# Layer-norm per-row statistics (variance, and the negative mean over the standard deviation) moved from the vector engine to the scalar engine for the steady-state slots

A Trainium2 kernel in raw Bass, reviewed for correctness before it was run.

## The reference

~~~python
import numpy as np
import jax
import jax.numpy as jnp
def _softmax(x, axis=-1):
    return jax.nn.softmax(x, axis=axis)
def _gelu(x):
    return jax.nn.gelu(x, approximate=True)
def _silu(x):
    return jax.nn.silu(x)
def _sigmoid(x):
    return jax.nn.sigmoid(x)
def _layernorm(x, axis=-1, eps=1e-05):
    m = jnp.mean(x, axis=axis, keepdims=True)
    v = jnp.var(x, axis=axis, keepdims=True)
    return (x - m) / jnp.sqrt(v + eps)
def _scatter_add(tgt, idx, src, axis=0):
    return tgt.at[idx].add(src)
def _segment_sum(src, seg, n):
    return jax.ops.segment_sum(src, seg, n)
kernel_name = 'mk_xattn_seq_d1_seqx_r2_0a0028'
def setup_inputs(seed: int=0):
    np.random.seed(seed)
    _w = jnp.asarray
    def _rec_inputs():
        import jax
        import jax.numpy as jnp
        _rk = jax.random.key(seed)
        x = -0.0002928 + 1 * jax.random.normal(jax.random.fold_in(_rk, 1), (16, 512, 512), jnp.float32)
        _lenS = 512 - jax.random.randint(jax.random.fold_in(_rk, 7), (16,), 0, max(1, 512 // 4) + 1, jnp.int32)
        _lenS2 = 77 - jax.random.randint(jax.random.fold_in(_rk, 8), (16,), 0, max(1, 77 // 4) + 1, jnp.int32)
        _ctx_1024P = jax.random.normal(jax.random.fold_in(_rk, 11), (16, 16, 512), jnp.float32)
        _ctx_1024c = jax.random.dirichlet(jax.random.fold_in(_rk, 511), 0.3 * jnp.ones((16,), jnp.float32), (16, 77))
        _ctx_1024t = jnp.einsum('bsk,bkd->bsd', _ctx_1024c, _ctx_1024P)
        _ctx_1024t = _ctx_1024t * jax.lax.rsqrt(jnp.mean(jnp.square(_ctx_1024t)) + 1e-12) * 0.953939
        ctx_1024 = -1.39393e-06 + 0.999914 * (_ctx_1024t + 0.3 * jax.random.normal(jax.random.fold_in(_rk, 611), (16, 77, 512), jnp.float32))
        return (x, ctx_1024)
    x, ctx_1024 = _rec_inputs()
    def _L0_xattn_setup():
        import jax, jax.numpy as jnp
        import numpy as np
        D_MODEL = 512
        NUM_HEADS = 16
        D_K = D_MODEL // NUM_HEADS
        def _layer_norm(x, gamma, beta, eps=1e-05):
            mu = jnp.mean(x, axis=-1, keepdims=True)
            var = jnp.mean(jnp.square(x - mu), axis=-1, keepdims=True)
            return (x - mu) * jax.lax.rsqrt(var + eps) * gamma + beta
        key = jax.random.key(seed)
        ks = jax.random.split(key, 12)
        B, S = (2, 1024)
        s = 1.0 / np.sqrt(D_MODEL)
        inp = {'query': jax.random.normal(ks[0], (B, S, D_MODEL), jnp.float32), 'key': jax.random.normal(ks[1], (B, S, D_MODEL), jnp.float32), 'value': jax.random.normal(ks[2], (B, S, D_MODEL), jnp.float32), 'Wq': jax.random.normal(ks[3], (D_MODEL, D_MODEL), jnp.float32) * s, 'bq': jnp.zeros((D_MODEL,), jnp.float32), 'Wk': jax.random.normal(ks[4], (D_MODEL, D_MODEL), jnp.float32) * s, 'bk': jnp.zeros((D_MODEL,), jnp.float32), 'Wv': jax.random.normal(ks[5], (D_MODEL, D_MODEL), jnp.float32) * s, 'bv': jnp.zeros((D_MODEL,), jnp.float32), 'Wo': jax.random.normal(ks[6], (D_MODEL, D_MODEL), jnp.float32) * s, 'bo': jnp.zeros((D_MODEL,), jnp.float32), 'ln_gamma': jnp.ones((D_MODEL,), jnp.float32), 'ln_beta': jnp.zeros((D_MODEL,), jnp.float32)}
        return inp
    _L0_xattn_all = _L0_xattn_setup()
    _L0_xattn_in = {k: v for k, v in _L0_xattn_all.items() if k in ('Wq', 'bq', 'Wk', 'bk', 'Wv', 'bv', 'Wo', 'bo', 'ln_gamma', 'ln_beta')}
    del _L0_xattn_all
    return {'x': x, 'ctx_1024': ctx_1024, 'L0_xattn_Wq': _L0_xattn_in['Wq'], 'L0_xattn_bq': _L0_xattn_in['bq'], 'L0_xattn_Wk': _L0_xattn_in['Wk'], 'L0_xattn_bk': _L0_xattn_in['bk'], 'L0_xattn_Wv': _L0_xattn_in['Wv'], 'L0_xattn_bv': _L0_xattn_in['bv'], 'L0_xattn_Wo': _L0_xattn_in['Wo'], 'L0_xattn_bo': _L0_xattn_in['bo'], 'L0_xattn_ln_gamma': _L0_xattn_in['ln_gamma'], 'L0_xattn_ln_beta': _L0_xattn_in['ln_beta']}
def reference(x, ctx_1024, L0_xattn_Wq, L0_xattn_bq, L0_xattn_Wk, L0_xattn_bk, L0_xattn_Wv, L0_xattn_bv, L0_xattn_Wo, L0_xattn_bo, L0_xattn_ln_gamma, L0_xattn_ln_beta):
    import jax
    import jax.numpy as jnp
    def _L0_xattn_ref(query, key, value, Wq, bq, Wk, bk, Wv, bv, Wo, bo, ln_gamma, ln_beta):
        import jax, jax.numpy as jnp
        import numpy as np
        D_MODEL = 512
        NUM_HEADS = 16
        D_K = D_MODEL // NUM_HEADS
        def _layer_norm(x, gamma, beta, eps=1e-05):
            mu = jnp.mean(x, axis=-1, keepdims=True)
            var = jnp.mean(jnp.square(x - mu), axis=-1, keepdims=True)
            return (x - mu) * jax.lax.rsqrt(var + eps) * gamma + beta
        B, S, _ = query.shape
        def split_heads(x):
            return x.reshape(B, -1, NUM_HEADS, D_K).transpose(0, 2, 1, 3)
        Q = split_heads(query @ Wq + bq)
        K = split_heads(key @ Wk + bk)
        V = split_heads(value @ Wv + bv)
        scores = jnp.einsum('bhqd,bhkd->bhqk', Q, K) / np.sqrt(D_K).astype(np.float32)
        attn = jax.nn.softmax(scores, axis=-1)
        ctx = jnp.einsum('bhqk,bhkd->bhqd', attn, V)
        ctx = ctx.transpose(0, 2, 1, 3).reshape(B, S, D_MODEL)
        out = ctx @ Wo + bo
        return _layer_norm(out + query, ln_gamma, ln_beta)
    x = _L0_xattn_ref(x, ctx_1024, ctx_1024, L0_xattn_Wq, L0_xattn_bq, L0_xattn_Wk, L0_xattn_bk, L0_xattn_Wv, L0_xattn_bv, L0_xattn_Wo, L0_xattn_bo, L0_xattn_ln_gamma, L0_xattn_ln_beta)
    return x
_drawn_inputs = setup_inputs
def setup_inputs(seed=0):
    import zlib
    import numpy as np
    out = dict(_drawn_inputs(seed))
    spreads = {'L0_xattn_bq': (0.0, 0.397),
     'L0_xattn_bk': (0.0, 0.8),
     'L0_xattn_bv': (0.0, 0.1),
     'L0_xattn_bo': (0.0, 0.1),
     'L0_xattn_ln_gamma': (1.0, 0.2),
     'L0_xattn_ln_beta': (0.0, 0.1)}
    factors = {}
    for name, (base, spread) in spreads.items():
        noise = np.random.default_rng([zlib.crc32(name.encode()), seed]).standard_normal(out[name].shape)
        drawn = base * np.exp(spread * noise) if base else spread * noise
        out[name] = jnp.asarray(drawn.astype(out[name].dtype))
    for name, factor in factors.items():
        out[name] = (out[name] * factor).astype(out[name].dtype)
    return out
~~~

## The kernel before

This version passed the check below.

Parts that the change does not touch are left out, as marked.

~~~python
from contextlib import ExitStack
import concourse.bass as bass
from concourse import mybir
F32 = mybir.dt.float32
F32R = mybir.dt.float32r
ALU = mybir.AluOpType
ACT = mybir.ActivationFunctionType
AX_X = mybir.AxisListType.X
P = 128
D = 512
KC = D // P
DK = 32
HC = P // DK
NCH = D // P
HALF = 2 * HC
KP = 3 * DK
PAIR = 2 * NCH
EPS = 1e-5
LAG_SPLIT = -5
LAG_LOAD_X = -6
LAG_SCORE = 3
LAG_PV = 4
LAG_OUT = 8
LAG_NORM = 9
LAG_NORMALIZE = 10
LAG_SCALE = 11
LAG_STORE = 11
WO_SLOTS = (6, 7)
V_FIRST = 4
V_SLOTS = (0, 1, 2, 3, 4, 5)
class Slot:
# ... lines 32 to 39 left out
    def is_first(self):
        return isinstance(self.u, int) and PAIR * self.u + self.k == 0
def at_least(engine, sem, value):
    if not isinstance(value, int) or value > 0:
        engine.wait_ge(sem, value)
def all_at_least(engine, *waits):
    for _, value in waits:
        if not isinstance(value, int):
            engine.compute_val(value)
    for sem, value in waits:
        at_least(engine, sem, value)
def v_tiles(B, S2):
# ... lines 52 to 59 left out
def project_context(nc, a, keep, kh_dram, kl_dram, v_dram, B, S2):
    NK = B * S2
    NT = 3
# ... lines 63 to 66 left out
    PK = 2 * NT
    CX = 3
# ... lines 69 to 71 left out
    with ExitStack() as ctx:
        def sb(name, shape, dt):
            return ctx.enter_context(nc.sbuf_tensor(name, shape, dt))
        def sem(name):
            return ctx.enter_context(nc.semaphore(name))
# ... lines 77 to 83 left out
        pk = [ctx.enter_context(nc.psum_tensor(f"pk{i}", [P, D], F32)) for i in range(PK)]
        pv = [ctx.enter_context(nc.psum_tensor(f"pvv{i}", [P, D], F32)) for i in range(2)]
# ... lines 86 to 97 left out
        with nc.Block() as block:
            @block.sync
            def _(sp):
                def load_xt(n):
                    if n >= 2:
                        sp.wait_ge(xh_ready, n - 1)
                        sp.wait_ge(xl_ready, n - 1)
                    sp.dma_start(xt[:, n % 2, :], a["x_t"][0, P * n:P * (n + 1), :]).then_inc(xt_in[n % 2], 16)
                def by_chunk(w):
# ... lines 107 to 113 left out
                sp.dma_start(bk_col[:], a["bk"]).then_inc(biases_in, 16)
                sp.dma_start(keep["bq_col"][:], a["bq"]).then_inc(keep["bq_in"], 16)
                sp.dma_start(bv_row[:], a["bv"].partition_broadcast(P)).then_inc(biases_in, 16)
                sp.dma_start(w_raw[1][:], by_chunk(a["Wv"])).then_inc(wv_in, 16)
# ... lines 118 to 130 left out
                for i in range(2):
                    sp.wait_ge(k_stored[i], 16 * KC)
                sp.wait_ge(keep["kb0_zeroed"], 1)
                src = kh_dram.rearrange("(c j d) (b k) -> b j d c k", j=HC, d=DK, k=S2)[0]
                for j in range(HC):
                    sp.dma_start(keep["kb0"][DK * j:DK * (j + 1), :, S2 * j:S2 * (j + 1)].bitcast(F32),
                                 src[j]).then_inc(keep["kb_in"][0], 16)
                for i, (r, n) in enumerate(tiles_v):
                    sp.wait_ge(v_out, i + 1)
                    sp.dma_start(v_dram[r:r + n, :], y[0:n, i % 4, :]).then_inc(v_stored[i % 4], 16)
            @block.scalar
            def _(act):
# ... lines 143 to 145 left out
                def k_high(i):
# ... lines 147 to 150 left out
                    nc.scalar.activation(kth[:, c % 2, lo:hi], pk[i % PK][:, 0:hi - lo], ACT.Identity,
                                         bias=bk_col[:, c:c + 1]).then_inc(k_high_out, 1)
                def x_high(n):
                    act.wait_ge(xt_in[n % 2], 16 * (n // 2 + 1))
                    nc.scalar.copy(xh[:, 0, n, :], xt[:, n % 2, :]).then_inc(xh_ready, 1)
                for kc in range(KC):
                    act.wait_ge(wk_in[kc], 16)
# ... lines 158 to 177 left out
            def _(dve):
# ... lines 179 to 191 left out
                    low(i)
                dve.wait_ge(biases_in, 32)
                for i in range(PK):
                    k_low(i)
                for kc in range(KC):
                    low(3 * KC + kc)
                for i in range(PK, 2 * PK):
                    k_low(i)
                for i, (r, n) in enumerate(tiles_v):
                    dve.wait_ge(v_summed, i + 1)
                    if i >= 4:
                        dve.wait_ge(v_stored[i % 4], 16 * (i // 4))
                    nc.vector.tensor_tensor(y[0:n, i % 4, :], pv[i % 2][0:n, :], bv_row[0:n, :],
                                            ALU.add).then_inc(v_out, 1)
            @block.gpsimd
            def _(pool):
                nc.gpsimd.memset(keep["kb0"][:].bitcast(F32), 0.0).then_inc(keep["kb0_zeroed"], 1)
                nc.gpsimd.memset(keep["minus_half"][:], -0.5)
                sel = keep["sel"]
                nc.gpsimd.memset(sel[:], 0.0).then_inc(sel_ready, 1)
                for b in range(KP // DK):
                    pool.wait_ge(sel_ready, b + 1)
                    nc.gpsimd.affine_select(out=sel[:], in_=sel[:], compare_op=ALU.not_equal, fill=1.0, base=-DK * b,
                                            pattern=[[-1, DK]], channel_multiplier=1).then_inc(sel_ready, 1)
                def x_low(n):
                    pool.wait_ge(xh_ready, n + 1)
                    nc.gpsimd.tensor_tensor(xl[:, 0, n, :], xt[:, n % 2, :], xh[:, 0, n, :].bitcast(F32),
                                            ALU.subtract).then_inc(xl_ready, 1)
                x_low(0)
                x_low(1)
                for i, (raw, hi, lo) in enumerate(second):
                    pool.wait_ge(q_high, i + 1)
                    nc.gpsimd.tensor_tensor(lo, raw, hi.bitcast(F32), ALU.subtract).then_inc(q_low, 1)
                x_low(2)
                x_low(3)
            @block.tensor
            def _(pe):
# ... lines 229 to 247 left out
                for i, (r, m) in enumerate(tiles_v):
                    if i >= 2:
                        pe.wait_ge(v_out, i - 1)
                    v_products(nc, keep, pv[i % 2], cx1, r, m).then_inc(v_summed, 1)
def attend(nc, a, keep, kh_dram, kl_dram, v_dram, out, B, S, S2):
    NG = B * NCH
    QT = S // P
    NM = B * QT
    NS = NM - QT
    assert QT == NCH and B % 2 == 0
    SCALE = float(DK) ** -0.5
    QI = 3 * DK
    KR = QI + 1
    QB = S // DK
    wqh, wql, woh, wol, bq_col = (keep[n] for n in ("wqh", "wql", "woh", "wol", "bq_col"))
    xt, xh, xl, y, sel, minus_half, bv_row = (
        keep[n] for n in ("xt", "xh", "xl", "y", "sel", "minus_half", "bv_row"))
    ch, cl = keep["ch"], keep["cl"]
    xt_in, xh_ready, xl_ready, v_stored, v_summed, v_out = (
        keep[n] for n in ("xt_in", "xh_ready", "xl_ready", "v_stored", "v_summed", "v_out"))
    tiles_v = v_tiles(B, S2)
    VT = len(tiles_v)
# ... lines 270 to 273 left out
    with ExitStack() as ctx:
        def sb(name, shape, dt):
            return ctx.enter_context(nc.sbuf_tensor(name, shape, dt))
        def psum(name):
            return ctx.enter_context(nc.psum_tensor(name, [P, 512], F32))
        def sem(name):
            return ctx.enter_context(nc.semaphore(name))
        qh, ql = (sb(n, [P, 2, 2, S], F32R) for n in ("qh", "ql"))
        z = sb("z", [P, 2, HC, 2, S], F32R)
        ks = sb("ks", [P, 2, NCH * HC, S2], F32R)
        kb = [keep["kb0"], sb("kb1", [P, NCH, HC * S2], F32R)]
        vb = sb("vb", [P, 2, D], F32)
        nm, nmt = sb("nm", [P, QT, DK], F32), sb("nmt", [P, 2, QT, DK], F32)
        prob = sb("prob", [P, 2, HC, S], F32)
        part = sb("part", [KP, 2, HC * QB], F32)
        rec = sb("rec", [P, 2, QB], F32)
        rden = sb("rden", [P, S], F32)
        cx = sb("cxt", [P, 2, S], F32)
        xn = sb("xn", [P, 2, D], F32)
        gamma, beta, bo = (sb(n, [P, D], F32) for n in ("gamma_row", "beta_row", "bo_row"))
        stats = sb("stats", [P, 4, 6], F32)
        mv = sb("mv", [P, 4, 2], F32)
        ve, rstd, nmr = (sb(n, [P, 4, 1], F32) for n in ("ve", "rstd", "nmr"))
        ysum, ssd, nmean = (sb(n, [P, 4, 1], F32) for n in ("ysum", "ssd", "nmean"))
        p_q, p_o = (psum(n) for n in ("p_q", "p_o"))
        p_v = [psum(f"p_v{i}") for i in range(2)]
        p_s = [psum(f"p_s{i}") for i in range(2)]
        p_a = [psum(f"p_a{i}") for i in range(2)]
        xn_in = [sem(f"xn_in{i}") for i in range(2)]
        kb_in = keep["kb_in"]
        ks_in = [sem(f"ks_in{i}") for i in range(2)]
        vb_in = [sem(f"vb_in{i}") for i in range(2)]
        wo_in = [sem(f"wo_in{i}") for i in range(2)]
        z_in = [sem(f"z_in{i}") for i in range(2)]
        mx_in = [sem(f"mx_in{i}") for i in range(2)]
        stored = [sem(f"stored{i}") for i in range(4)]
        rows_in = sem("rows_in")
        x_last_in = [sem(f"x_last_in{t}") for t in range(QT)]
        q_summed, a_summed, s_summed, pv_summed, o_summed = (
            sem(n) for n in ("q_summed", "a_summed", "s_summed", "pv_summed", "o_summed"))
        wo_high, qh_ready, prob_ready, ch_ready, normed = (
            sem(n) for n in ("wo_high", "qh_ready", "prob_ready", "ch_ready", "normed"))
        max_turned, part_ready, rec_ready = (sem(n) for n in ("max_turned", "part_ready", "rec_ready"))
        squared, const_pool = sem("squared"), sem("const_pool")
        ql_ready, max_ready, rden_ready, cx_ready, y_ready, stats_ready = (
            sem(n) for n in ("ql_ready", "max_ready", "rden_ready", "cx_ready", "y_ready", "stats_ready"))
        mv_ready, ve_ready, nmr_ready, const_dve, y_last_scaled, y_last_done, nmean_ready, rows_tail = (
            sem(n) for n in ("mv_ready", "ve_ready", "nmr_ready", "const_dve", "y_last_scaled", "y_last_done", "nmean_ready", "rows_tail"))
        xb_ready, rstd_ready, scaled, y_done, cl_ready, kb1_zeroed, xb_last_ready, wo_low = (
            sem(n) for n in ("xb_ready", "rstd_ready", "scaled", "y_done", "cl_ready", "kb1_zeroed",
                             "xb_last_ready", "wo_low"))
        Z_DMAS, KB_DMAS, KS_DMAS, MX_DMAS = 3 * HC, HC, 3, P // DK
        last_banks = [(p_q, ql_ready, NG), (p_a[0], max_ready, NG * QT), (p_a[1], max_ready, NG * QT),
                      (p_s[0], prob_ready, NG * HC)]
        gamma_tail, beta_tail = p_s[1], p_v[1]
        x_last = [xt[:, 0, :], xt[:, 1, :], bv_row[:], vb[:, B % 2, :]]
        def rows(m):
            if isinstance(m.u, int) and PAIR * m.u + m.k >= NS:
                return x_last[m.k % QT]
            return y[:, m.k % 4, :]
        def last_batch_chunk(g, lag):
            if isinstance(g.u, int) and 0 <= PAIR * g.u + g.k - lag - (NG - NCH) < NCH:
                return PAIR * g.u + g.k - lag - (NG - NCH)
            return None
        def last_tile(n):
            if isinstance(n.u, int) and 0 <= PAIR * n.u + n.k - NG < QT:
# ... lines 340 to 349 left out
        def v_in_slot(g):
            if not isinstance(g.u, int):
                return []
            return [V_FIRST + n for n, k in enumerate(V_SLOTS[:VT - V_FIRST]) if k == PAIR * g.u + g.k]
# ... lines 354 to 373 left out
        def _(sp):
# ... lines 375 to 448 left out
            for m in (NS - 2, NS - 1):
                sp.wait_ge(y_last_done, m - NS + 3)
                sp.dma_start(out_dram[m], y[:, m % 4, :]).then_inc(stored[m % 4], 16)
            sp.wait_ge(y_done, NS - 1)
            sp.dma_start(out_dram[NS], x_last[0]).then_inc(stored[0], 16)
            for n, t in enumerate((1, 2, 3)):
                sp.wait_ge(y_last_done, n + 3)
                sp.dma_start(out_dram[NS + t], x_last[t]).then_inc(stored[t], 16)
            for i in range(4):
                sp.wait_ge(stored[i], 16 * (NM // 4))
        @block.tensor
        def _(pe):
            def project_q(g, kc):
                i, c = g.k // NCH % 2, g.k % NCH
                if kc == 0:
                    if c == 0:
                        pe.wait_ge(xh_ready, g.over(NCH, 1, KC))
                        pe.wait_ge(xl_ready, g.over(NCH, 1, KC))
                    at_least(pe, ql_ready, g.over(1))
                for n, (w, x) in enumerate(((wqh, xh), (wqh, xl), (wql, xh))):
# ... lines 469 to 524 left out
            def project_out(m, kc):
                i, t = m.k // QT % 2, m.k % QT
                if kc == 0:
                    if m.is_first():
                        pe.wait_ge(v_out, VT)
                        pe.wait_ge(wo_high, KC)
                        pe.wait_ge(wo_low, KC)
# ... lines 532 to 555 left out
            def project_v(i):
                pe.wait_ge(v_out, i)
                r, n = tiles_v[i]
                v_products(nc, keep, p_vp[:], keep["cx2"], r - V_FIRST * P, n).then_inc(v_summed, 1)
            def slot(g):
                s, v, o = g.back(LAG_SCORE), g.back(LAG_PV), g.back(LAG_OUT)
# ... lines 562 to 574 left out
                for kc in range(KC):
                    if kc == 2 and not g.valid(NG):
                        sums(v)
                    if o.valid(NS):
                        project_out(o, kc)
                    if s.valid(NG) and g.valid(NG) and kc in (1, 2):
                        scores(s, kc + 1)
                    if s.valid(NG) and not g.valid(NG) and kc in (2, 3):
                        scores(s, kc)
                    if g.valid(NG):
                        rowmax_scores(g, kc)
                c = last_batch_chunk(g, LAG_PV + 1)
                if c is not None:
                    project_last(c)
            run(pe, slot)
            project_last(NCH - 1)
        @block.scalar
        def _(act):
            def exp(g, j):
                act.wait_ge(s_summed, g.over(1, 0, HC) + j + 1)
                if j == 0:
# ... lines 596 to 598 left out
                    at_least(act, part_ready, g.over(1, -1))
                nc.scalar.activation(prob[0:S2, g.k % 2, j, :], p_s[j % 2][0:S2, :], ACT.Exp, scale=SCALE).then_inc(prob_ready, 1)
            def split_x_high(n):
                i = n.k // KC % 2
                act.wait_ge(xt_in[n.k % 2], n.over(2, 1, 16))
                if n.k % KC == 0:
                    at_least(act, q_summed, n.over(KC, -1, NCH))
                nc.scalar.copy(xh[:, i, n.k % KC, :], xt[:, n.k % 2, :]).then_inc(xh_ready, 1)
            def q_high(g):
                i = g.k // 2 % 2
                act.wait_ge(q_summed, g.over(1, 1))
                at_least(act, a_summed, g.over(1, -3, QT))
                if g.k % 2 == 0:
                    at_least(act, z_in[i], g.over(4, 0, 16 * Z_DMAS))
                nc.scalar.activation(qh[:, i, g.k % 2, :], p_q[:], ACT.Identity,
                                     bias=bq_col[:, g.k % NCH:g.k % NCH + 1]).then_inc(qh_ready, 1)
            def ctx_high(g):
                i = g.k // NCH % 2
                act.wait_ge(cx_ready, g.over(1, 1))
                if g.back(2).is_first():
                    act.wait_ge(v_summed, VT)
                if g.k % NCH == 0:
                    at_least(act, o_summed, g.over(NCH, -1, QT))
                nc.scalar.copy(ch[:, i, g.k % NCH, :], cx[:, g.k % 2, :]).then_inc(ch_ready, 1)
            def square(m):
                i = m.k % 4
                act.wait_ge(y_ready, m.over(1, 1))
                nc.scalar.activation(xn[:, m.k % 2, :], y[:, i, :], ACT.Square, bias=ysum[:, i, :], scale=-float(D),
                                     accum_out=ssd[:, i, :]).then_inc(squared, 1)
            def load_residual(m):
                if m.is_first():
                    act.wait_ge(wo_low, 2)
                    act.wait_ge(wo_high, 2)
                all_at_least(act, (squared, m.over(1, -1)))
                act.dma_start(xn[:, m.k % 2, :], x_dram[m.over(1)]).then_inc(xn_in[m.k % 2], 16)
            def load_xt(n):
                all_at_least(act, (xh_ready, n.over(1, -1)), (xl_ready, n.over(1, -1)))
                act.dma_start(xt[:, n.k % 2, :], xt_dram[n.over(1)]).then_inc(xt_in[n.k % 2], 16)
            def load_last(t):
                if t < 2:
                    act.wait_ge(xh_ready, NG - 1 + t)
                    act.wait_ge(xl_ready, NG - 1 + t)
                if t == 3:
                    act.wait_ge(pv_summed, NG - NCH)
                act.dma_start(x_last[t], x_dram[NS + t]).then_inc(x_last_in[t], 16)
            def normalize(m):
                i = m.k % 4
                act.wait_ge(nmr_ready, m.over(1, 1))
                nc.scalar.activation(rows(m), rows(m), ACT.Identity, bias=nmr[:, i, :],
                                     scale=rstd[:, i, :]).then_inc(normed, 1)
            def store_v(i):
                r, n = tiles_v[i]
                act.wait_ge(v_out, i + 1)
                act.dma_start(v_dram.rearrange("b k d -> (b k) d")[r:r + n, :],
                             y[0:n, i % 4, :]).then_inc(v_stored[i % 4], 16)
            def split_wo_high(kc):
                act.wait_ge(wo_in[kc % 2], 16 * (kc // 2 + 1))
                act.wait_ge(v_summed, VT)
                nc.scalar.copy(keep["woh"][:, kc, :], wo_raw[kc]).then_inc(wo_high, 1)
            act.wait_ge(keep["bq_in"], 16)
            def slot(g):
                s, v, m, n = g.back(LAG_SCORE), g.back(LAG_PV), g.back(LAG_NORM), g.back(LAG_SPLIT)
                w = v.back(1)
                if g.k % 2 == 0 and w.valid(NG) and not single(w):
                    ctx_high(w)
                if g.valid(NG):
                    q_high(g)
                if s.valid(NG):
                    exp(s, 0)
                    exp(s, 1)
                if m.valid(NS):
                    square(m)
                if g.back(LAG_NORM - 2).valid(NS):
                    load_residual(g.back(LAG_NORM - 2))
                if s.valid(NG):
                    exp(s, 2)
                    exp(s, 3)
                if g.k % 2 == 1 and w.valid(NG) and not single(w):
                    ctx_high(w)
                if v.valid(NG) and single(v):
                    ctx_high(v)
                if g.back(LAG_NORMALIZE).valid(NS):
                    normalize(g.back(LAG_NORMALIZE))
                if g.is_first():
                    split_x_high(Slot(0, KC))
                if is_last(g):
                    i = g.k // 2 % 2
                    act.wait_ge(ql_ready, NG)
                    for j in range(HC):
                        act.dma_start(z[DK * 2:DK * 3, i, j, :, :].bitcast(F32),
                                      ql[DK * j:DK * (j + 1), i, :, :].bitcast(F32)).then_inc(z_in[i], 16)
                if n.valid(NG):
                    split_x_high(n)
                if g.back(LAG_LOAD_X).valid(NG):
                    load_xt(g.back(LAG_LOAD_X))
                t = last_tile(g.back(LAG_LOAD_X))
                if t is not None and t < QT - 1:
                    load_last(t)
                if last_tile(g.back(-1)) == 0:
                    load_last(QT - 1)
# ... lines 699 to 706 left out
            def square_last(t):
                act.wait_ge(y_ready, NS + t + 1)
                act.wait_ge(ve_ready, NS - 4 + t + 1)
                nc.scalar.activation(xn[:, t % 2, :], x_last[t], ACT.Square, bias=ysum[:, t, :], scale=-float(D),
                                     accum_out=ssd[:, t, :]).then_inc(squared, 1)
            def normalize_last(t):
                act.wait_ge(nmr_ready, NS - 2 + t + 1)
                nc.scalar.activation(x_last[t], x_last[t], ACT.Identity, bias=nmr[:, t, :],
                                     scale=rstd[:, t, :]).then_inc(normed, 1)
            act.wait_ge(prob_ready, NG * HC)
            nc.scalar.copy(gamma_tail[:], gamma[:]).then_inc(rows_tail, 1)
            square(Slot(0, NS - 2))
            normalize(Slot(0, NS - 3))
            act.wait_ge(rec_ready, NG)
            nc.scalar.copy(beta_tail[:], beta[:]).then_inc(rows_tail, 1)
            ctx_high(Slot(0, NG - 1))
            square(Slot(0, NS - 1))
# ... lines 724 to 729 left out
        def _(dve):
            nc.vector.memset(nm[:], 0.0).then_inc(const_dve, 1)
            dve.wait_ge(const_dve, 1)
            dve.wait_ge(keep["bq_in"], 16)
            def add_residual(m):
                i = m.k % 4
# ... lines 736 to 738 left out
                nc.vector.scalar_tensor_tensor(out=y[:, i, :], in0=p_o[:], scalar=0.0, in1=xn[:, m.k % 2, :],
                                               op0=ALU.add, op1=ALU.add,
                                               accum_out=ysum[:, i, :]).then_inc(y_ready, 1)
            def sum_keys(g):
                dve.wait_ge(prob_ready, g.over(1, 1, HC))
# ... lines 744 to 758 left out
            def variance_of_squares(m):
                i = m.k % 4
                dve.wait_ge(squared, m.over(1, 1))
                nc.vector.tensor_scalar(ve[:, i, :], ssd[:, i, :], 1.0 / D ** 3, EPS, ALU.mult, ALU.add).then_inc(ve_ready, 1)
            def minus_mean_over_std(m):
                i = m.k % 4
                dve.wait_ge(rstd_ready, m.over(1, 1))
                nc.vector.tensor_scalar(nmr[:, i, :], ysum[:, i, :], rstd[:, i, :], -1.0 / D, ALU.mult,
                                        ALU.mult).then_inc(nmr_ready, 1)
            def divide(g):
                i = g.k % 2
# ... lines 770 to 788 left out
            def add_bv(i):
                dve.wait_ge(v_summed, i + 1)
                dve.wait_ge(v_stored[i % 4], 16 * (i // 4))
                n = tiles_v[i][1]
                nc.vector.tensor_tensor(y[0:n, i % 4, :], p_vp[0:n, :], bv_row[0:n, :],
                                        ALU.add).then_inc(v_out, 1)
            def turn_maxima(g):
                i = g.k // 2 % 2
                dve.wait_ge(max_ready, g.over(1, 1, QT))
                at_least(dve, mx_in[i], g.over(4, 0, 16 * MX_DMAS))
                nc.vector.transpose(nmt[:, i, :, :], nm[:]).then_inc(max_turned, 1)
            def slot(g):
                v, m = g.back(LAG_PV), g.back(LAG_NORM)
                if m.valid(NS) and not g.valid(NG):
                    add_residual(m)
                w = v.back(1)
                if g.k % 2 == 0 and w.valid(NG) and not single(w):
                    spread(w)
                    divide(w)
                if v.valid(NG) and (g.k % 2 == 1 or not g.valid(NG)):
                    sum_keys(v)
                if g.back(LAG_NORMALIZE).valid(NS):
                    minus_mean_over_std(g.back(LAG_NORMALIZE))
                if m.valid(NS) and g.valid(NG):
                    add_residual(m)
                if g.valid(NG):
                    q_low(g)
                if v.valid(NG) and single(v):
                    invert_sums(v)
                    spread(v)
                    divide(v)
                if v.valid(NG) and not single(v) and g.k % 2 == 1:
                    invert_sums(v)
                    spread(w)
                    divide(w)
                if m.valid(NS):
                    variance_of_squares(m)
                if g.valid(NG):
                    for t in range(QT):
                        row_maxima(g, t)
                        if t == 1 and v.valid(NG) and g.k % 2 == 0:
                            sum_keys(v)
                        if t == 1:
                            for i in v_in_slot(g):
                                add_bv(i)
                    if g.k % 2 == 1:
                        turn_maxima(g)
            run(dve, slot, NG + LAG_PV - 1)
            def add_last(t):
                dve.wait_ge(o_summed, NS + t + 1)
                dve.wait_ge(xb_last_ready, t + 1)
                dve.wait_ge(squared, NS - 4 + t + 1)
                nc.vector.scalar_tensor_tensor(out=x_last[t], in0=last_banks[t][0][:], scalar=0.0, in1=x_last[t],
                                               op0=ALU.add, op1=ALU.add, accum_out=ysum[:, t, :]).then_inc(y_ready, 1)
            def minus_mean(m, n):
                dve.wait_ge(y_ready, m + 1)
                nc.vector.tensor_scalar(nmean[:, m % 4, :], ysum[:, m % 4, :], -1.0 / D, None,
                                        ALU.mult).then_inc(nmean_ready, 1)
                dve.wait_ge(nmean_ready, n + 1)
            def center_scale(m, n):
                minus_mean(m, n)
                dve.wait_ge(squared, m + 1)
                dve.wait_ge(rows_tail, 1)
                nc.vector.scalar_tensor_tensor(out=rows(Slot(0, m)), in0=rows(Slot(0, m)), scalar=nmean[:, m % 4, :],
                                               in1=gamma_tail[:], op0=ALU.add, op1=ALU.mult).then_inc(y_last_scaled, 1)
            def divide_shift(m, n):
                dve.wait_ge(rstd_ready, m + 1)
                dve.wait_ge(y_last_scaled, n + 1)
                dve.wait_ge(rows_tail, 2)
                nc.vector.scalar_tensor_tensor(out=rows(Slot(0, m)), in0=rows(Slot(0, m)), scalar=rstd[:, m % 4, :],
                                               in1=beta_tail[:], op0=ALU.mult, op1=ALU.add).then_inc(y_last_done, 1)
            add_residual(Slot(0, NS - 2))
            sum_keys(Slot(0, NG - 1))
# ... lines 862 to 888 left out
        def _(pool):
            nc.gpsimd.memset(kb[1][:].bitcast(F32), 0.0).then_inc(kb1_zeroed, 1)
            pool.wait_ge(kb1_zeroed, 1)
            nc.gpsimd.memset(ks[QI:KR, :, :, :].bitcast(F32), 1.0).then_inc(const_pool, 1)
            pool.wait_ge(const_pool, 1)
            nc.gpsimd.memset(prob[DK * 2:KP, :, :, :], 0.0).then_inc(const_pool, 1)
            pool.wait_ge(const_pool, 2)
            def split_x_low(n):
                i = n.k // KC % 2
                pool.wait_ge(xh_ready, n.over(1, 1))
                nc.gpsimd.tensor_tensor(xl[:, i, n.k % KC, :], xt[:, n.k % 2, :],
                                        xh[:, i, n.k % KC, :].bitcast(F32), ALU.subtract).then_inc(xl_ready, 1)
            def inverse_std(m):
                i = m.k % 4
                pool.wait_ge(ve_ready, m.over(1, 1))
                nc.gpsimd.tensor_tensor(rstd[:, i, :], ve[:, i, :], minus_half[:], ALU.pow).then_inc(rstd_ready, 1)
            def scale(m):
                pool.wait_ge(normed, m.over(1, 1))
                nc.gpsimd.tensor_tensor(rows(m), rows(m), gamma[:], ALU.mult).then_inc(scaled, 1)
            def shift(m):
                pool.wait_ge(scaled, m.over(1, 1))
                nc.gpsimd.tensor_tensor(rows(m), rows(m), beta[:], ALU.add).then_inc(y_done, 1)
            def ctx_low(g):
                i = g.k // NCH % 2
# ... lines 913 to 915 left out
            def add_bo(m):
                if m.is_first():
                    pool.wait_ge(rows_in, 48)
                pool.wait_ge(xn_in[m.k % 2], m.over(2, 1, 16))
                nc.gpsimd.tensor_tensor(xn[:, m.k % 2, :], xn[:, m.k % 2, :], bo[:], ALU.add).then_inc(xb_ready, 1)
            def add_bo_last(t):
                pool.wait_ge(x_last_in[t], 16)
                nc.gpsimd.tensor_tensor(x_last[t], x_last[t], bo[:], ALU.add).then_inc(xb_last_ready, 1)
            def slot(g):
                v, m, n, b = g.back(LAG_PV), g.back(LAG_NORM), g.back(LAG_SPLIT), g.back(LAG_NORM - 1)
# ... lines 926 to 943 left out
                t = last_tile(g.back(LAG_SPLIT + 1))
                if t is not None and t < QT - 1:
                    add_bo_last(t)
                if last_tile(g) == 0:
                    add_bo_last(QT - 1)
                for kc in wo_in_slot(g):
                    pool.wait_ge(wo_high, kc + 1)
                    nc.gpsimd.tensor_tensor(keep["wol"][:, kc, :], wo_raw[kc],
                                            keep["woh"][:, kc, :].bitcast(F32), ALU.subtract).then_inc(wo_low, 1)
            run(pool, slot, NG + LAG_PV - 1)
            def scale_last(t):
                pool.wait_ge(normed, NS - 2 + t + 1)
                nc.gpsimd.tensor_tensor(x_last[t], x_last[t], gamma[:], ALU.mult).then_inc(scaled, 1)
            def inverse_std_last(t):
                if t < 2:
                    pool.wait_ge(normed, NS - 4 + t + 1)
                else:
                    pool.wait_ge(y_last_done, t - 1)
                inverse_std(Slot(0, NS + t))
            add_bo(Slot(0, NS - 1))
            scale(Slot(0, NS - 4))
            shift(Slot(0, NS - 4))
            inverse_std(Slot(0, NS - 2))
            ctx_low(Slot(0, NG - 1))
            scale(Slot(0, NS - 3))
            inverse_std(Slot(0, NS - 1))
            shift(Slot(0, NS - 3))
# ... lines 971 to 974 left out
            inverse_std_last(3)
            pool.wait_ge(scaled, NS - 1)
            nc.gpsimd.tensor_tensor(x_last[0], x_last[0], beta[:], ALU.add).then_inc(y_done, 1)
def xattn(nc, a, out):
    B, S, _ = a["x"].shape
    S2 = a["ctx_t"].shape[1] // B
    kh_dram = nc.dram_tensor("k_high", (D, B * S2), F32, kind="Internal").ap()
    kl_dram = nc.dram_tensor("k_low", (D, B * S2), F32, kind="Internal").ap()
    v_dram = nc.dram_tensor("v_all", (B, S2, D), F32, kind="Internal").ap()
    with ExitStack() as ctx:
        keep = {n: ctx.enter_context(nc.sbuf_tensor(n, [P, KC, D], F32R)) for n in ("wqh", "wql", "woh", "wol")}
        for n, shape, dt in (("bq_col", [P, KC], F32),
                             ("xt", [P, 2, S], F32),
                             ("xh", [P, 2, KC, S], F32R),
                             ("xl", [P, 2, KC, S], F32R),
                             ("y", [P, 4, D], F32),
                             ("kb0", [P, NCH, HC * S2], F32R),
                             ("bv_row", [P, D], F32),
                             ("sel", [KP, DK], F32), ("minus_half", [P, 1], F32)):
            keep[n] = ctx.enter_context(nc.sbuf_tensor(n, shape, dt))
        keep["wvh"], keep["wvl"] = keep["woh"], keep["wol"]
        n2, part = B * S2 - V_FIRST * P, 2 * KC * S
        assert KC * n2 <= part - 2 * S
        for n in ("ch", "cl"):
            buffer = ctx.enter_context(nc.sbuf_tensor(n, [P, part], F32R))
            keep[n] = buffer[:].rearrange("p (b c s) -> p b c s", b=2, c=KC)
            keep.setdefault("cx2", []).append(buffer[:, part - KC * n2:part].rearrange("p (c n) -> p c n", c=KC))
        for n in ("bq_in", "xh_ready", "xl_ready", "kb0_zeroed", "v_summed", "v_out"):
            keep[n] = ctx.enter_context(nc.semaphore(n))
        for n, count in (("xt_in", 2), ("v_stored", 4), ("kb_in", 2)):
            keep[n] = [ctx.enter_context(nc.semaphore(f"{n}{i}")) for i in range(count)]
        project_context(nc, a, keep, kh_dram, kl_dram, v_dram.rearrange("b k d -> (b k) d"), B, S2)
        attend(nc, a, keep, kh_dram, kl_dram, v_dram, out, B, S, S2)
def kernel(**inputs):
    import numpy as np
    import concourse.bacc as bacc
    from concourse.bass_utils import run_bass_kernel_spmd
    x = np.ascontiguousarray(inputs["x"])
    context = np.asarray(inputs["ctx_1024"])
    w = {n: np.asarray(inputs[f"L0_xattn_{n}"])
         for n in ("Wq", "bq", "Wk", "bk", "Wv", "bv", "Wo", "bo", "ln_gamma", "ln_beta")}
    arrays = {"x": x, "x_t": np.ascontiguousarray(x.transpose(0, 2, 1)),
              "ctx_t": np.ascontiguousarray(context.reshape(-1, D).T)}
    for n, v in w.items():
        arrays[n] = np.ascontiguousarray(v.reshape(KC, P).T if n in ("bq", "bk") else v)
    nc = bacc.Bacc("TRN2", target_bir_lowering=False, num_devices=1, dynamic_dma_scratch_size=2048)
    a = {n: nc.dram_tensor(f"in_{n}", v.shape, mybir.dt.from_np(v.dtype), kind="ExternalInput").ap()
         for n, v in arrays.items()}
    out = nc.dram_tensor("out_0_dram", x.shape, F32, kind="ExternalOutput").ap()
# ... lines 1024 to 1027 left out
~~~

## The change

The vector engine carries most of the load in the steady-state slots, so two small [P, 1] steps of the layer norm move to the scalar engine while `g.valid(NG)` holds. `variance` forms `ssd / D**3 + EPS` with an Identity activation whose bias is a new constant tile `eps`. `mean_over_std` forms `ysum * rstd * (-1/D)` in two scalar-engine operations through a scratch tile `over_d`. The drain slots and the hand-written tail keep the old vector-engine forms, and both forms signal the same `ve_ready` and `nmr_ready` counts.

~~~diff
--- before.py
+++ after.py
@@ -206,8 +206,9 @@
             @block.gpsimd
             def _(pool):
                 nc.gpsimd.memset(keep["kb0"][:].bitcast(F32), 0.0).then_inc(keep["kb0_zeroed"], 1)
                 nc.gpsimd.memset(keep["minus_half"][:], -0.5)
+                nc.gpsimd.memset(keep["eps"][:], EPS).then_inc(keep["eps_set"], 1)
                 sel = keep["sel"]
                 nc.gpsimd.memset(sel[:], 0.0).then_inc(sel_ready, 1)
                 for b in range(KP // DK):
                     pool.wait_ge(sel_ready, b + 1)
@@ -293,9 +294,9 @@
         gamma, beta, bo = (sb(n, [P, D], F32) for n in ("gamma_row", "beta_row", "bo_row"))
         stats = sb("stats", [P, 4, 6], F32)
         mv = sb("mv", [P, 4, 2], F32)
         ve, rstd, nmr = (sb(n, [P, 4, 1], F32) for n in ("ve", "rstd", "nmr"))
-        ysum, ssd, nmean = (sb(n, [P, 4, 1], F32) for n in ("ysum", "ssd", "nmean"))
+        ysum, ssd, nmean, over_d = (sb(n, [P, 4, 1], F32) for n in ("ysum", "ssd", "nmean", "over_d"))
         p_q, p_o = (psum(n) for n in ("p_q", "p_o"))
         p_v = [psum(f"p_v{i}") for i in range(2)]
         p_s = [psum(f"p_s{i}") for i in range(2)]
         p_a = [psum(f"p_a{i}") for i in range(2)]
@@ -316,10 +317,10 @@
         max_turned, part_ready, rec_ready = (sem(n) for n in ("max_turned", "part_ready", "rec_ready"))
         squared, const_pool = sem("squared"), sem("const_pool")
         ql_ready, max_ready, rden_ready, cx_ready, y_ready, stats_ready = (
             sem(n) for n in ("ql_ready", "max_ready", "rden_ready", "cx_ready", "y_ready", "stats_ready"))
-        mv_ready, ve_ready, nmr_ready, const_dve, y_last_scaled, y_last_done, nmean_ready, rows_tail = (
-            sem(n) for n in ("mv_ready", "ve_ready", "nmr_ready", "const_dve", "y_last_scaled", "y_last_done", "nmean_ready", "rows_tail"))
+        mv_ready, ve_ready, nmr_ready, const_dve, y_last_scaled, y_last_done, nmean_ready, rows_tail, over_d_ready = (
+            sem(n) for n in ("mv_ready", "ve_ready", "nmr_ready", "const_dve", "y_last_scaled", "y_last_done", "nmean_ready", "rows_tail", "over_d_ready"))
         xb_ready, rstd_ready, scaled, y_done, cl_ready, kb1_zeroed, xb_last_ready, wo_low = (
             sem(n) for n in ("xb_ready", "rstd_ready", "scaled", "y_done", "cl_ready", "kb1_zeroed",
                              "xb_last_ready", "wo_low"))
         Z_DMAS, KB_DMAS, KS_DMAS, MX_DMAS = 3 * HC, HC, 3, P // DK
@@ -624,8 +625,19 @@
                 i = m.k % 4
                 act.wait_ge(y_ready, m.over(1, 1))
                 nc.scalar.activation(xn[:, m.k % 2, :], y[:, i, :], ACT.Square, bias=ysum[:, i, :], scale=-float(D),
                                      accum_out=ssd[:, i, :]).then_inc(squared, 1)
+            def variance(m):
+                i = m.k % 4
+                act.wait_ge(squared, m.over(1, 1))
+                nc.scalar.activation(ve[:, i, :], ssd[:, i, :], ACT.Identity, bias=keep["eps"][:],
+                                     scale=1.0 / D ** 3).then_inc(ve_ready, 1)
+            def mean_over_std(m):
+                i = m.k % 4
+                act.wait_ge(rstd_ready, m.over(1, 1))
+                nc.scalar.mul(over_d[:, i, :], rstd[:, i, :], -1.0 / D).then_inc(over_d_ready, 1)
+                act.wait_ge(over_d_ready, m.over(1, 1))
+                nc.scalar.activation(nmr[:, i, :], ysum[:, i, :], ACT.Copy, scale=over_d[:, i, :]).then_inc(nmr_ready, 1)
             def load_residual(m):
                 if m.is_first():
                     act.wait_ge(wo_low, 2)
                     act.wait_ge(wo_high, 2)
@@ -655,8 +667,9 @@
                 act.wait_ge(wo_in[kc % 2], 16 * (kc // 2 + 1))
                 act.wait_ge(v_summed, VT)
                 nc.scalar.copy(keep["woh"][:, kc, :], wo_raw[kc]).then_inc(wo_high, 1)
             act.wait_ge(keep["bq_in"], 16)
+            act.wait_ge(keep["eps_set"], 1)
             def slot(g):
                 s, v, m, n = g.back(LAG_SCORE), g.back(LAG_PV), g.back(LAG_NORM), g.back(LAG_SPLIT)
                 w = v.back(1)
                 if g.k % 2 == 0 and w.valid(NG) and not single(w):
@@ -667,8 +680,10 @@
                     exp(s, 0)
                     exp(s, 1)
                 if m.valid(NS):
                     square(m)
+                    if g.valid(NG):
+                        variance(m)
                 if g.back(LAG_NORM - 2).valid(NS):
                     load_residual(g.back(LAG_NORM - 2))
                 if s.valid(NG):
                     exp(s, 2)
@@ -676,8 +691,10 @@
                 if g.k % 2 == 1 and w.valid(NG) and not single(w):
                     ctx_high(w)
                 if v.valid(NG) and single(v):
                     ctx_high(v)
+                if g.back(LAG_NORMALIZE).valid(NS) and g.valid(NG):
+                    mean_over_std(g.back(LAG_NORMALIZE))
                 if g.back(LAG_NORMALIZE).valid(NS):
                     normalize(g.back(LAG_NORMALIZE))
                 if g.is_first():
                     split_x_high(Slot(0, KC))
@@ -806,9 +823,9 @@
                     spread(w)
                     divide(w)
                 if v.valid(NG) and (g.k % 2 == 1 or not g.valid(NG)):
                     sum_keys(v)
-                if g.back(LAG_NORMALIZE).valid(NS):
+                if g.back(LAG_NORMALIZE).valid(NS) and not g.valid(NG):
                     minus_mean_over_std(g.back(LAG_NORMALIZE))
                 if m.valid(NS) and g.valid(NG):
                     add_residual(m)
                 if g.valid(NG):
@@ -820,9 +837,9 @@
                 if v.valid(NG) and not single(v) and g.k % 2 == 1:
                     invert_sums(v)
                     spread(w)
                     divide(w)
-                if m.valid(NS):
+                if m.valid(NS) and not g.valid(NG):
                     variance_of_squares(m)
                 if g.valid(NG):
                     for t in range(QT):
                         row_maxima(g, t)
@@ -989,18 +1006,18 @@
                              ("xl", [P, 2, KC, S], F32R),
                              ("y", [P, 4, D], F32),
                              ("kb0", [P, NCH, HC * S2], F32R),
                              ("bv_row", [P, D], F32),
-                             ("sel", [KP, DK], F32), ("minus_half", [P, 1], F32)):
+                             ("sel", [KP, DK], F32), ("minus_half", [P, 1], F32), ("eps", [P, 1], F32)):
             keep[n] = ctx.enter_context(nc.sbuf_tensor(n, shape, dt))
         keep["wvh"], keep["wvl"] = keep["woh"], keep["wol"]
         n2, part = B * S2 - V_FIRST * P, 2 * KC * S
         assert KC * n2 <= part - 2 * S
         for n in ("ch", "cl"):
             buffer = ctx.enter_context(nc.sbuf_tensor(n, [P, part], F32R))
             keep[n] = buffer[:].rearrange("p (b c s) -> p b c s", b=2, c=KC)
             keep.setdefault("cx2", []).append(buffer[:, part - KC * n2:part].rearrange("p (c n) -> p c n", c=KC))
-        for n in ("bq_in", "xh_ready", "xl_ready", "kb0_zeroed", "v_summed", "v_out"):
+        for n in ("bq_in", "xh_ready", "xl_ready", "kb0_zeroed", "eps_set", "v_summed", "v_out"):
             keep[n] = ctx.enter_context(nc.semaphore(n))
         for n, count in (("xt_in", 2), ("v_stored", 4), ("kb_in", 2)):
             keep[n] = [ctx.enter_context(nc.semaphore(f"{n}{i}")) for i in range(count)]
         project_context(nc, a, keep, kh_dram, kl_dram, v_dram.rearrange("b k d -> (b k) d"), B, S2)
~~~

## The check

The check is the build for the chip, then a run in the instruction-level simulator with its race detector on. The run must end, and the outputs must be finite and agree with the reference within bounds. The ways it can end:

A. it passes
B. a data race: two accesses to the same memory (SBUF, PSUM or DRAM) that nothing orders, a PSUM bank conflict among them
C. a semaphore race: a wait that different increments can meet, or an increment or clear that is not ordered with a wait and can change what the wait sees
D. deadlock or hang: instructions wait on each other for ever, whether the build finds the cycle, the simulator stops, or the run times out
E. NaN or inf turns up in an output or on the way
F. wrong values: finite, but they differ from the reference by more than the check allows
G. a read of memory that was never written or still holds another tile's data, or an access out of bounds
H. the build refuses the kernel: no space, an operand or instruction that the hardware rules do not allow, or a check of the builder such as low-precision accumulation
I. the chip stops the program with an error

## The review, before the run

Sizes: B=16 and S=512 give NG=64, NM=64, NS=60. ACT and DVE both run slots 0 to 66.

**Who increments what.**
- `variance(m)` runs on ACT for g=9..63, so m=0..54. DVE's `variance_of_squares` takes m=55 onward.
- `mean_over_std(m)` runs on ACT for g=10..63, so m=0..53. DVE's `minus_mean_over_std` takes m=54 onward.
- Both semaphores now have two producing engines, and the handover needs an order.

**Handover of `ve_ready` (ACT's 55th, DVE's 56th).** In DVE slot 64, `minus_mean_over_std(54)` precedes `variance_of_squares(55)` and waits `rstd_ready` >= 55. Pool gives that only after its own wait for `ve_ready` >= 55. DVE's increment therefore follows ACT's. Safe.

**Handover of `nmr_ready` (ACT's 54th, DVE's 55th).** This place deserves the least trust.
- The visible ACT order in slot 63 is `square(54)`, `variance(54)`, `load_residual(56)`, `exp(60, 2)`, `exp(60, 3)`, any `ctx_high`, `mean_over_std(53)`, `normalize(53)`.
- DVE's `minus_mean_over_std(54)` in slot 64 waits only for `rstd_ready` >= 55. That chain goes back to pool's `inverse_std(54)` and then to ACT's `variance(54)`, which stands before `mean_over_std(53)`.
- Other DVE waits earlier in slot 64 do not help. `add_residual(55)` needs row 55's output product and residual (`load_residual(55)`, ACT slot 62), and presumably the store of row 51. `sum_keys(60)` needs `prob_ready` >= 244, which `exp(60, 3)` supplies, also before `mean_over_std(53)`. `spread`/`divide` of chunk 59 depends on PE work for that chunk.
- Nothing visible orders DVE's increment after ACT's 54th. `normalize(53)` waits `nmr_ready` >= 54, and 53 ACT increments plus DVE's one can satisfy it while `mean_over_std(53)` is still in flight.
- Then `bias=nmr[:, 1, :]` would be read stale. The Trainium skill, "VectorE: DVE Perf Modes", says program order does not protect a same-engine read after write.
- In likely timing, `sum_keys(60)` keeps DVE busy long enough for ACT to win, so values would probably be right. The order is still accidental.

**Data hazards of the moved reads and writes.**
- `ysum[i]`: ACT reads it for row m; DVE rewrites it in `add_residual(m+4)`. The row's residual load is issued after `normalize(m)` has waited for `nmr_ready`, and `xb_ready` carries that order. Safe.
- `rstd[i]`: pool rewrites it after `ve_ready` for m+4. `variance(m+4)` is in ACT slot m+13, after both ACT reads in slot m+10. Safe.
- `ve[i]`: ACT rewrites it in slot m+13, having waited `rstd_ready` for row m in slot m+10. DVE's first rewrites follow through `squared`. Safe.
- `ssd` has its wait on `squared`; `over_d` has its wait on `over_d_ready`, 54 increments for 54 waits. Reuse after four rows follows `normalize(m)`'s wait for `nmr_ready` on ACT.
- `eps`: pool memset, `eps_set`, and `act.wait_ge(keep["eps_set"], 1)` before any use. Initialised and ordered.

**Deadlock.** ACT waits in slot g for pool's `inverse_std(g-10)`. `normalize` already depended on it through DVE. No new cycle.

**Space.** Visible attend-time tiles come to about 221 KB per partition of 229,376 bytes, less 2,048 bytes of DMA scratch. The additions are 20 bytes. Project-time buffers are partly hidden, but only 4 bytes are added there.

**Numerics and legality.** ACT computes `func(scale * in + bias)` with immediate or [128,1] operands (the Trainium skill, "ScalarE: Activation LUTs"). `1/D**3` and `-1/D` are powers of two, so results match the old form closely. No PSUM access is added.

Chances: A 25%, B 6%, C 60%, D 2%, E 1%, F 2%, G 1%, H 3%, I 0%.

Forecast: C.

## The result

The version failed with a semaphore race.

~~~text
SemaphoreRace: DVE (I-5374) increments semaphore 180:nmr_ready from 54 to 55 and is not ordered after Activation (I-4320)'s wait for it >= 54, which can be met by Activation (I-4318) (incremented it to 54) and also by this update: on hardware the wait may pass after either.
~~~

## The repair

A later version passed the same check. Against the failing version:

~~~diff
--- before.py
+++ after.py
@@ -769,22 +769,26 @@
                 else:
                     nc.vector.reciprocal(rec[:], den_pair.rearrange("p (i r) -> p i r", r=QB)).then_inc(rec_ready, 2)
             def spread(g):
                 dve.wait_ge(rec_ready, pair_end(g))
                 at_least(dve, cx_ready, g.over(1))
                 nc.vector.transpose(rden[:].rearrange("p (i r) -> p i r", r=DK),
                                     rec[:, g.k % 2, :].unsqueeze(2).broadcast_to([P, QB, DK])).then_inc(rden_ready, 1)
             def variance_of_squares(m):
                 i = m.k % 4
+                if PAIR * m.u + m.k == NG - LAG_NORM:
+                    dve.wait_ge(rstd_ready, NG - LAG_NORM)
                 dve.wait_ge(squared, m.over(1, 1))
                 nc.vector.tensor_scalar(ve[:, i, :], ssd[:, i, :], 1.0 / D ** 3, EPS, ALU.mult, ALU.add).then_inc(ve_ready, 1)
             def minus_mean_over_std(m):
                 i = m.k % 4
+                if PAIR * m.u + m.k == NG - LAG_NORMALIZE:
+                    dve.wait_ge(normed, NG - LAG_NORMALIZE)
                 dve.wait_ge(rstd_ready, m.over(1, 1))
                 nc.vector.tensor_scalar(nmr[:, i, :], ysum[:, i, :], rstd[:, i, :], -1.0 / D, ALU.mult,
                                         ALU.mult).then_inc(nmr_ready, 1)
             def divide(g):
                 i = g.k % 2
                 dve.wait_ge(rden_ready, g.over(1, 1))
                 at_least(dve, ch_ready, g.over(1, -1))
                 at_least(dve, cl_ready, g.over(1, -1))
                 nc.vector.tensor_tensor(cx[:, g.k % 2, :], p_v[0 if single(g) else g.k % 2][:], rden[:], ALU.mult).then_inc(cx_ready, 1)
~~~

## Which parts matter

Each of these was run through the same check:

- only the part of the repair at lines 778 to 778 (from `dve.wait_ge(squared, m.over(1, 1))`) of the failing version: failed with a semaphore race, as before
- only the part of the repair at lines 782 to 782 (from `dve.wait_ge(rstd_ready, m.over(1, 1))`) of the failing version: passed the check

## Why

**The fault.** The change splits the increments of `nmr_ready` between two engines. ACT now runs `mean_over_std` while `g.valid(NG)` holds, and DVE keeps `minus_mean_over_std` under `and not g.valid(NG)`. NG is B * NCH = 64 and `LAG_NORMALIZE` is 10. ACT therefore gives the increments for rows 0 to 53 in slots 10 to 63, and DVE takes over with row 54 in slot 64.

In slot 63, ACT's code order is `variance(54)`, later `mean_over_std(53)`, then `normalize(53)`. `mean_over_std(53)` brings the count to 54. `normalize(53)` begins with `act.wait_ge(nmr_ready, m.over(1, 1))`, which is a wait for 54.

In slot 64, DVE calls `minus_mean_over_std(54)`. Its only own wait is `dve.wait_ge(rstd_ready, m.over(1, 1))`, for 55. Pool gives the 55th `rstd_ready` after the 55th `ve_ready`, and that comes from `variance(54)`. On ACT, `variance(54)` stands before `mean_over_std(53)`, so the chain ends too early to include either the 54th increment of `nmr_ready` or the wait for it. No other DVE wait visible in slot 64 before `minus_mean_over_std(54)` reaches `mean_over_std(53)`.

DVE's increment can then be the 54th, on top of 53 from ACT, while ACT's own 54th is still in flight. This is the message: DVE takes `nmr_ready` "from 54 to 55", and the wait "for it >= 54" can be met by the ACT increment "and also by this update".

Earlier waits are not exposed. `normalize(52)` waits in ACT's slot 62, before `variance(54)`, so DVE's chain covers it. Before the change, DVE alone gave the loop's increments of `nmr_ready`, so there was no handover.

**The repair.** The line that removes the fault is `dve.wait_ge(normed, NG - LAG_NORMALIZE)`, under a test that picks row 54. The 54th `normed` is signalled by `normalize(53)` itself, after its wait has passed. DVE's first `nmr_ready` increment now follows that wait, so only ACT's own increment can meet it. This is a real cure, because it adds the missing order. That part alone passed the check.

The other part, `dve.wait_ge(rstd_ready, NG - LAG_NORM)` in `variance_of_squares`, has nothing to do with the reported race. Alone it failed as before. It stands after `minus_mean_over_std(54)` in DVE's slot 64, so it comes too late to delay that increment. It also waits for 55 on `rstd_ready`, which DVE has already waited for in that same slot. The `ve_ready` handover was therefore already ordered, and the passing run without this line agrees.

**Not settled.** Part of the kernel is left out, the body of `Slot` included. The reading of `over(1, 1)` as row number plus one agrees with the counts in the message and with the repair. No run shows whether the wrong increment would ever arrive first, or whether output values would change.

## On a chip

It could do harm: if DVE's increment arrived first, `normalize(53)` could start before ACT's write of `nmr[:, 1, :]` had landed and use row 49's value as its bias. That follows from the code, and the Trainium skill, "VectorE: DVE Perf Modes", supports it by reporting stale reads of an accumulator output used as the next ScalarE operation's scale when no semaphore stands between. How likely this is on silicon is not run.

## The review in hindsight

The review was right, and it named the exact pair of instructions. The deciding step was to treat each semaphore as changing producers and to ask what orders the new producer's first increment behind the old one's last increment: "Nothing visible orders DVE's increment after ACT's 54th." It followed `rstd_ready` >= 55 back to `variance(54)` and saw that this stands before `mean_over_std(53)` in the same ACT slot. It then checked DVE's other waits in slot 64 instead of stopping at the first one.

It also separated the two handovers correctly. It called `ve_ready` safe because `minus_mean_over_std(54)` already waits for 55 `rstd_ready`. The part runs agree.

One small step is weak. `ysum` is called "Safe" because `normalize(m)` "has waited for `nmr_ready`". For row 53 that is the very wait found to be loose, so the argument as given does not cover that row. The forecast does not depend on it.

## What to carry to other kernels

When work on one semaphore moves from one engine to another partway through a loop, equal totals are not enough. Find each wait, on any engine, for a count that the old engine's increments are meant to reach, and check that the new engine's first increment is ordered after that wait has passed, or after the old engine's increments that it counts. A chain back to an earlier instruction in the same slot does not cover the later ones. One way to add the order is a wait, before the new engine's first increment, on a semaphore that the consumer signals after its own wait; here the version with that one wait passed the check.
